# A change to a kernel

A Trainium2 kernel in raw Bass. Each change is traced through the code before it is run; then its result is given, and at the end why.

## The inputs

From the reference program:

~~~python
kernel_name = 'mk_hybrid_d1_jaxref_r8_90fca9'
~~~

The reference program's inputs, by name, type and shape:

~~~text
L0_attn_a_x: float32 [4, 1024, 128]
L0_attn_a_omega_proj_w: float32 [2016, 128]
L0_attn_a_omega_proj_b: float32 [2016]
L0_attn_a_omega_out_w: float32 [128, 64]
L0_attn_a_omega_out_b: float32 [128]
L0_attn_a_vq_proj_in_w: float32 [64, 128]
L0_attn_a_vq_proj_in_b: float32 [64]
L0_attn_a_vq_proj_out_w: float32 [128, 64]
L0_attn_a_vq_proj_out_b: float32 [128]
L0_attn_a_codebook: float32 [32, 64]
L0_attn_a_omega_mix: float32 []
L0_attn_a_vq_mix: float32 []
L0_attn_a_norm_w: float32 [128]
L0_attn_b_Wq: float32 [16, 8, 128]
L0_attn_b_bq: float32 [16, 8]
L0_attn_b_Wk: float32 [16, 8, 128]
L0_attn_b_bk: float32 [16, 8]
L0_attn_b_Wv: float32 [16, 8, 128]
L0_attn_b_bv: float32 [16, 8]
L0_attn_b_Wo: float32 [128, 128]
L0_attn_b_bo: float32 [128]
L0_ffn_router_w: float32 [8, 128]
L0_ffn_w1: float32 [8, 128, 256]
L0_ffn_w2: float32 [8, 256, 128]
~~~

## The kernel

This version passes the check below. Parts that the changes do not touch are left out, as marked.

~~~python
from contextlib import ExitStack
import concourse.bass as bass
from concourse import mybir
ALU = mybir.AluOpType
ACT = mybir.ActivationFunctionType
AX = mybir.AxisListType
F32 = mybir.dt.float32
F32R = mybir.dt.float32r
I32 = mybir.dt.int32
U32 = mybir.dt.uint32
SP, PE = mybir.EngineType.SP, mybir.EngineType.PE
P = 128
B, L, D = 4, 1024, 128
TPB = L // P
BLK = 512
NBLK = B * L // BLK
TPK = BLK // P
LNA = 4
# ... lines 19 to 23 left out
H, DH = 16, 8
HG = 4
NG = H // HG
RB = 32
STEPS = 2 * TPB
# ... lines 29 to 32 left out
C_ID, C_NMQ, C_NMK, C_IOTA, C_ONE, C_END = 0, 128, 129, 130, 162, 163
# ... lines 34 to 44 left out
RT = (2 * L + E * (P - 1)) // P
TG = 4
RGROUPS = -(-RT // TG)
PAIRS = -(-RT // 2)
GROUPS = B * NG
# ... lines 50 to 67 stand in the diff
        return "route", b - 1, kk // 10
    if g == 3 and b < B - 1 and kk in (6, 10):
# ... lines 70 to 73 left out
def max_task(s):
    G, kk = divmod(s, STEPS)
# ... lines 76 to 89 left out
def bank_order():
    AR, DR = {}, {}
# ... lines 92 to 103 left out
def hybrid_layer(nc, a, out):
    AR, DR = bank_order()
    ctx = ExitStack()
    with ctx:
        def sb(name, shape, dt=F32):
            return ctx.enter_context(nc.sbuf_tensor(name, shape, dt))
        def ps(name, shape, dt=F32):
            return ctx.enter_context(nc.psum_tensor(name, shape, dt))
        def sem(name):
            return ctx.enter_context(nc.semaphore(name))
# ... lines 114 to 118 left out
        K = sb("K", [P, NG, L], F32R)
        Q = sb("Q", [P, NG, L], F32R)
        PB = sb("PB", [P, 3, HG, BLK])
# ... lines 122 to 138 stand in the diff
        ones = sb("ones", [P, P])
        ones_r = sb("ones_r", [P, P], F32R)
        crow_r = sb("crow_r", [P, B * D], F32R)
        hb = sb("hb", [P, TPK, D])
# ... lines 143 to 149 stand in the diff
        w_om = SC[:]
        ob = SC[:, 0:1024].rearrange("p (t c) -> p t c", c=P)
# ... lines 152 to 154 left out
        qf = SC[:, 3072:4096].rearrange("p (u n) -> p u n", u=2)
# ... lines 156 to 162 left out
        pbf = PB[:].rearrange("p a j n -> p (a j n)")
        hTs = VH[:, 0:1024].rearrange("p (u n) -> p u n", u=2)
# ... lines 165 to 171 stand in the diff
        first_rows, later_rows = (hbs[:, b:b + 2].rearrange("p a i d -> p (a i d)") for b in (0, 2))
        lines_back = [v.rearrange("p (k i d) -> p k i d", k=2, d=D)
                      for v in (first_rows, SC[:, 0:2048], later_rows, first_rows)]
        hfe = hbs[:, B - 1].rearrange("p i d -> p (i d)")
# ... lines 176 to 181 stand in the diff
        ve = sb("ve", [P, LNA * TPK])
        rs = sb("rs", [P, LNA * TPK])
# ... lines 184 to 220 left out
        mxc = sb("mxc", [P, TPK, HG])
        mxr = sb("mxr", [P, TPK, HG])
# ... lines 223 to 263 left out
        misc = ps("misc", [P, BLK])
        act_banks = (six[:, 0, :], six[:, 1, :], misc[:])
        S = {n: sem(n) for n in (
            "x0_loaded", "x1_loaded", "x2_loaded", "x3_loaded", "cst_loaded", "w1_loaded", "w2_loaded",
            "wom_loaded", "vq_loaded", "attw_loaded", "wqk_loaded", "ub_loaded",
            "dve_step", "h_ready", "shift_ready", "h_scaled", "bias_loaded", "bias_turned",  "lnt_done", "ht_ready", "hlo_ready",
            "wqk_split", "pool_zeroed", "fills_done",
# ... lines 271 to 273 left out
            "cbb_ready", "a2_done", "a2_sq", "t_ready", "x1_ready",
            "empty_ready", "emptied0", "emptied1", "emptied2", "emptied3", "tri_ready", "tri_step", "rows_ready", "rows_turned", "rows_stored",
            "lgs_done", "d2_ready", "ed2_ready", "both_ready", "rank_done", "dest_ready", "tw_ready",
            "sent0", "sent1", "sent2", "sent3", "line0", "line1", "line2", "line3", "line4", "line5",
            "lines_turned", "lines_stored", "hidp_done", "rlp_done", "unitp_turned", "sqp_done", "yp_done", "yg_stored",
# ... lines 279 to 285 stand in the diff
        x_loaded = [G_(f"x{b}_loaded") for b in range(B)]
        block = ctx.enter_context(nc.Block())
        def norm_count(n):
            return NBLK // 2 + n + 1
        def ln_count(kind, n):
            return sum(LN_BLOCKS[:kind]) + n + 1
        def low_count(kind, n):
            return sum(LN_BLOCKS[1:kind]) + n + 1
# ... lines 294 to 318 left out
        def act_taken(*key):
            return G_("act_taken"), AR[key] + 1
# ... lines 321 to 335 left out
        def wait_kept(engine, f, b):
            for k in range(3):
                engine.wait_ge(G_(f"kept{k}"), 16 * RGROUPS // 3 * (sparse_index(f, b) + 1))
# ... lines 339 to 348 left out
        def _(sp):
            xv = a["x"].rearrange("b (p i) d -> p b (i d)", p=P)
            for b in range(B):
                sp.dma_start(x[:, b * L:(b + 1) * L], xv[:, b, :]).then_inc(x_loaded[b], 16)
                if b == 0:
                    sp.dma_start(cst[:], a["cst"]).then_inc(G_("cst_loaded"), 16)
            sp.dma_start(w_om, a["w_om"]).then_inc(G_("wom_loaded"), 16)
            for dst, src in ((Wout, a["woutT"]), (wpi, a["wpiT"]), (wpo, a["wpoT"]), (code, a["cb"]),
                             (row[0:1, 0, :], a["bpo"]), (row[0:1, 1, :], a["bout"]), (row[0:1, 2, :], a["bo"]),
                             (bpc[:], a["bpi"].rearrange("a n -> n a")), (bpb, a["bpi"].broadcast_to([B, VD])),
                             (mix, a["mix"].broadcast_to([P, 1])), (vqm, a["vqm"].broadcast_to([P, 1])),
                             (nwb[:], a["nw"].broadcast_to([P, D])), (bvc[:], a["bv"].rearrange("a n -> n a"))):
                sp.dma_start(dst, src).then_inc(G_("vq_loaded"), 16)
# ... lines 362 to 370 stand in the diff
                             empty.rearrange("p (o d) -> p o d", o=1).broadcast_to([P, RT, D])
                             ).then_inc(G_(f"emptied{b}"), 16)
            sp.wait_ge(G_("empty_ready"), 1)
            empty_lines(0)
            for hv in range(2):
                sp.wait_ge(G_("par_taken"), 4 * (hv + 1))
                for b in range(B):
                    sp.dma_start(Ub[hv * 32:(hv + 1) * 32, b, :],
                                 par_buf[hv][b:b + 1, :].rearrange("o (i j) -> o i j", j=OD)
                                 ).then_inc(G_("ub_loaded"), 16)
            sp.wait_ge(G_("ub_loaded"), 32 * B)
            sp.dma_start(w1s[:].rearrange("p (e h) -> p e h", e=E),
                         a["w1"].rearrange("e d h -> d e h")).then_inc(G_("w1_loaded"), 16)
# ... lines 384 to 389 stand in the diff
                if n >= 2:
                    sp.wait_ge(G_("lines_turned"), RGROUPS * (n - 1))
                for g in range(RGROUPS):
                    if n:
                        sp.wait_ge(G_(f"line{g}"), 16 * n)
                    if f and b == 0 and g == 0:
                        sp.wait_ge(G_("act_filled"), AR["exp", STEP1 - STEPS - 1, HG - 1] + 1)
                    if f and b == 0 and g == 4:
                        sp.wait_ge(G_("act_filled"), len(AR))
                    t = slice(TG * g, min(RT, TG * (g + 1)))
                    sp.dma_start(lines_in[b][:, t, :], xs[b].rearrange("(r p) d -> p r d", p=P)[:, t, :]
                                 ).then_inc(G_(f"line{g}"), 16)
            def keep_lines(f, b, g):
                n = RGROUPS * sparse_index(f, b) + g
                sp.wait_ge(G_("yg_stored"), n + 1)
                t = slice(TG * g, min(RT, TG * (g + 1)))
                sp.dma_start(yd[b].rearrange("(r p) d -> p r d", p=P)[:, t, :],
# ... lines 407 to 409 left out
            def store(b, u):
                sp.dma_start(ov[:, ds(b, 1), u, :], x[:, ds(b * L + u * BLK, BLK)]
                             .rearrange("p (o n) -> p o n", o=1)).then_inc(G_("out_stored"), 16)
            for f in range(2):
                load_lines(f, 0)
                for m in range(RGROUPS * B):
                    if m % RGROUPS == RGROUPS - 3 and m // RGROUPS + 1 < B:
# ... lines 417 to 423 stand in the diff
                    store(b, u)
            sp.wait_ge(G_("out_stored"), 16 * NBLK)
        @block.gpsimd
        def _(pl):
            pl.memset(ones[:], 1.0).then_inc(G_("fills_done"), 1)
            pl.memset(empty, 0.0).then_inc(G_("empty_ready"), 1)
            pl.wait_ge(G_("fills_done"), 1)
            pl.tensor_copy(ones_r[:], ones[:]).then_inc(G_("fills_done"), 1)
# ... lines 432 to 454 left out
            def fetch(f, b, i):
                for k in range(2):
                    pl.indirect_dma_start(lines_back[b][:, k, i, :], None, yd[b],
                                          bass.IndirectOffsetOnAxis(ap=dest[:, b, k, i:i + 1], axis=0)
                                          ).then_inc(G_(f"back{b}{i // TPK}"), 16)
# ... lines 460 to 473 left out
            def low_part(kind, n):
                pl.wait_ge(*h_copied(kind, n))
                pl.tensor_tensor(hTl[:, ds((n % 4) * BLK, BLK)], hf_block(n), hTh[:, ds((n % 4) * BLK, BLK)]
                                 .bitcast(F32), ALU.subtract).then_inc(G_("hlo_ready"), 1)
            def hf_block(n):
                return VH[:, ds(1024 + (n % 2) * BLK, BLK)]
            def early_rows(f, b):
                pl.wait_ge(G_("scale_ready"), 1)
                for c in range(TPB):
                    ins = pl.tensor_scalar(hbs[:, b, c, :], x[:, b * L + c * D:b * L + (c + 1) * D],
# ... lines 484 to 494 stand in the diff
            for n in range(6, NBLK):
                residual_add(n)
            send(0, 1)
            pl.wait_ge(G_("wqk_split"), 4)
            pl.memset(Vg[:], 0.0).then_inc(G_("pool_zeroed"), 1)
            pl.wait_ge(G_("pool_zeroed"), 1)
            pl.memset(Vg[:, :, :, :, DH:DH + 1], 1.0).then_inc(G_("pool_zeroed"), 1)
# ... lines 502 to 505 left out
            for i in range(TPK):
                fetch(0, 1, i)
            def norm_block(n):
                pl.wait_ge(G_("stats_known"), n // 2)
                pl.wait_ge(*h_turned(2, n - 1))
                for i in range(TPK):
                    c = n * TPK + i
                    ins = pl.tensor_scalar(hb[:, i, :], x[:, ds(n * BLK + i * D, D)], mv2[:, c, 0:1], rs2[:, c:c + 1],
                                           ALU.subtract, ALU.mult)
                ins.then_inc(G_("h_ready"), 1)
            def bias_block(n):
                pl.wait_ge(G_("h_ready"), norm_count(n))
                xb = x[:, ds(n * BLK, BLK)].rearrange("p (t c) -> p t c", c=D)
                pl.tensor_tensor(xb, xb, cbb[:].rearrange("p (o c) -> p o c", o=1).broadcast_to([P, TPK, D]),
                                 ALU.add).then_inc(G_("x_biased"), 1)
# ... lines 521 to 537 stand in the diff
            def mix_results(b, u, k):
                pl.wait_ge(G_(f"back{b}{u}"), 16 * TPB)
# ... lines 540 to 542 left out
                xh = x[:, ds(b * L + u * BLK, BLK)].rearrange("p (i d) -> p i d", d=D)
                mixing(pl.tensor_tensor(y, y, pw[:, b, k, half].rearrange("p (i o) -> p i o", o=1)
                                        .broadcast_to([P, TPK, D]), ALU.mult))
# ... lines 546 to 550 left out
            def minus_max(G, half):
                pl.wait_ge(G_("mx_merged"), 2 * G + half + 1)
# ... lines 553 to 561 stand in the diff
                pl.tensor_tensor(qh, turned[:], qh.bitcast(F32), ALU.add).then_inc(G_("q_shifted"), 1)
            early = Chain(pl, G_("early_step"))
# ... lines 564 to 567 left out
            def early_places(b):
                pl.wait_ge(G_("tiles_ready"), b + 1)
                early(pl.tensor_tensor(upsum[:], tilesf[:].rearrange("p (o e) -> p o e", o=1).broadcast_to([P, E, E]),
# ... lines 571 to 586 left out
                early(pl.tensor_tensor(passed[:], iota[0:1, 0:RT].rearrange("p (r o) -> p r o", o=1)
                                       .broadcast_to([1, RT, E]), ends[0:1].rearrange("p (o e) -> p o e", o=1)
                                       .broadcast_to([1, RT, E]), ALU.subtract))
# ... lines 590 to 595 left out
                pl.tensor_copy(tw[:, b, 0:RT], tef[:]).then_inc(G_("places_early"), 1)
            def mix_block(i):
# ... lines 598 to 614 stand in the diff
            for i in range(4):
# ... lines 616 to 623 stand in the diff
                    group_values(g + 1)
                minus_max(G, 1)
                if G == 0:
                    for i in range(4, 6):
                        fetch(0, 3, i)
                elif G < 4:
# ... lines 630 to 642 stand in the diff
                    minus_max(G + 1, 0)
                if g < 2 and b < B - 1:
                    low_part(2, 2 * b + 2 + g)
                    bias_block(2 * b + 2 + g)
                if g == NG - 1 and b < B - 1:
# ... lines 648 to 655 stand in the diff
                    for i in range(6, TPB):
                        fetch(0, 3, i)
                    pl.wait_ge(G_("cbb_ready"), 1)
# ... lines 659 to 664 left out
                if G == GROUPS - 1:
# ... lines 666 to 673 left out
        def _(act):
            def ht_out(kind, n, guard=None):
                act.wait_ge(*h_turned(kind, n))
# ... lines 677 to 679 left out
                bank = act_banks[AR["ln", kind, n] % ACT_BANKS] if ring else misc[:]
                act.activation(VH[:, ds(1024 + (n % 2) * BLK, BLK)], bank, ACT.Copy)
                act.activation(hTh[:, ds((n % 4) * BLK, BLK)], bank, ACT.Copy
                               ).then_inc(G_("act_taken" if ring else "ht_ready"), 1)
            def first_norm(n):
# ... lines 685 to 687 left out
                scale = rs if n >= LNA else rs2
                for i in range(TPK):
                    c = n * TPK + i
                    at = n % LNA * TPK + i
                    ins = act.activation(hbA[:, n % LNA, i, :], x[:, c * D:(c + 1) * D], ACT.Identity,
                                         bias=nms[:, c:c + 1], scale=scale[:, at:at + 1])
# ... lines 694 to 703 left out
            for c in range(8):
                act.wait_ge(G_("par_done"), c + 1)
                act.activation(par_buf[c // 4][0:B, (c % 4) * BLK:(c % 4 + 1) * BLK], big[0:B, c % 4, :], ACT.Copy
                               ).then_inc(G_("par_taken"), 1)
            def square_sums(n):
                act.wait_ge(G_("a2_done"), n + 1)
                if n:
                    act.wait_ge(G_("a2_sq"), n)
                for i in range(TPK):
# ... lines 713 to 732 stand in the diff
                act.wait_ge(G_("rows_turned"), 2 * beside_index(f, b) + u + 1)
                if f or b:
                    act.wait_ge(G_("lgs_done"), beside_index(f, b))
                act.activation(hfs[:, u * BLK:(u + 1) * BLK], rows_bank(f, b), ACT.Copy).then_inc(G_("rows_stored"), 1)
# ... lines 737 to 739 left out
            def lines_out(f, b, g):
                n = RGROUPS * sparse_index(f, b) + g
                act.wait_ge(G_("lines_turned"), n + 1)
# ... lines 743 to 745 left out
                act.activation(hTs[:, n % 2, 0:w], line_bank[:, 0:w], ACT.Copy).then_inc(G_("lines_stored"), 1)
            def result_out(f, b, g):
# ... lines 748 to 752 left out
                act.activation(ys[:, n % 3, 0:w], result_bank(n)[:, 0:w], ACT.Copy).then_inc(G_("yg_stored"), 1)
# ... lines 754 to 760 left out
            def experts(f):
                lines_out(f, 0, 0)
                for s in range(PAIRS * B):
                    b, q = divmod(s, PAIRS)
                    if q % 2 == 0 and s + 2 < PAIRS * B:
                        lines_out(f, *divmod(s // 2 + 1, RGROUPS))
                    square_pair(f, b, q)
                    if s % 2 and s >= 3:
                        result_out(f, *divmod((s - 3) // 2, RGROUPS))
# ... lines 770 to 773 left out
                            second_weight(f, route)
                    if f and s in (1, 3):
# ... lines 776 to 789 stand in the diff
                    rows_out(0, 0, u)
                square_sums(NBLK - 1)
                second_weight(0, 0)
# ... lines 793 to 801 stand in the diff
                    rows_out(1, kk // 9 + 1, (7, 8, 10, 11).index(kk) % 2)
                elif kk == 13:
                    second_weight(1, 1)
            def attention_end(e):
                if e in (2, 3):
                    act.wait_ge(G_("obt_done"), e - 1)
                    act.activation(oT2[:, (e - 2) * BLK:(e - 1) * BLK], misc[:], ACT.Copy).then_inc(G_("obt_stored"), 1)
            def taken_bank(*key):
                act.wait_ge(G_("act_filled"), AR[key] + 1)
                return act_banks[AR[key] % ACT_BANKS]
            experts_begin()
            experts(0)
            def side_task(s):
# ... lines 815 to 817 left out
                if task[0] == "v":
                    if task[1] >= 2 and task[1] % 2 == 0:
                        act.wait_ge(G_("vg_ready"), 2 * task[1])
                    act.activation(Vst[:, (task[1] % 2) * BLK:(task[1] % 2 + 1) * BLK], taken_bank(*task), ACT.Copy
                                   ).then_inc(G_("act_taken"), 1)
                elif task[0] == "proj":
                    proj_out(*task[1:])
                elif task[0] == "route":
                    act.activation(hfe[:, task[2] * BLK:(task[2] + 1) * BLK], taken_bank(*task), ACT.Copy
                                   ).then_inc(G_("act_taken"), 1)
                elif task[0] == "turn":
                    if 2 * task[1] + task[2]:
                        act.wait_ge(G_("q_shifted"), 2 * task[1] + task[2])
                    act.activation(turned[:], taken_bank(*task), ACT.Copy).then_inc(G_("act_taken"), 1)
                elif task[0] == "rows":
                    act.activation(oT2[:, task[2] * BLK:(task[2] + 1) * BLK], taken_bank(*task), ACT.Copy
                                   ).then_inc(G_("act_taken"), 1)
                else:
                    ht_out(2, task[2], lo_free(2, task[2]))
            def acc_out(i):
# ... lines 838 to 840 left out
                act.activation(accS, acc[:], ACT.Copy).then_inc(G_("acc_stored"), 1)
            for s in range(STEP0, STEP1):
# ... lines 843 to 846 left out
                for j in range(HG if s >= 0 else 0):
# ... lines 848 to 852 left out
                    act.activation(PB[:, s % 3, j, :], scores, ACT.Exp).then_inc(G_("act_taken"), 1)
# ... lines 854 to 862 left out
        def _(dve):
# ... lines 864 to 898 left out
            def ln_norm(kind, n):
                if n:
                    dve.wait_ge(*h_turned(kind, n - 1))
# ... lines 902 to 906 left out
            for n in range(0, NBLK, LNA):
                for b in range(n // 2, (n + LNA) // 2):
                    dve.wait_ge(x_loaded[b], 16)
                mean, scale = (mv, rs) if n else (mv2, rs2)
# ... lines 911 to 938 left out
            dve.tensor_scalar(hm[:], hm[:], 1.0 / L, None, ALU.mult).then_inc(G_("hm_ready"), 1)
# ... lines 940 to 976 left out
            dve.tensor_tensor(Nn[:], misc[0:OD, 0:B * OD].rearrange("p (b j) -> p b j", b=B), Nn[:],
                              ALU.subtract).then_inc(G_("nn_ready"), 1)
# ... lines 979 to 1048 left out
            def largest_two():
# ... lines 1050 to 1052 left out
                dve.tensor_tensor(d2[:], m8b[:, :, 1], m8b[:, :, 0], ALU.subtract).then_inc(G_("d2_ready"), 1)
# ... lines 1054 to 1139 left out
            def rows(f, b):
# ... lines 1141 to 1222 left out
            def attention_end(e):
                if e == 0:
                    dve.wait_ge(G_("ot_done"), 1)
                    normalise(8 * B - 1, misc[:]).then_inc(G_("o_normed"), 1)
                elif e in (3, 4):
                    dve.wait_ge(G_("wo_done"), e - 2)
                    add_output(B - 1, e - 3, misc[:]).then_inc(G_("x_added"), 1)
# ... lines 1230 to 1232 left out
            def maxima(s, i):
                t, th = divmod((s + AHEAD) % STEPS, 2)
                dst = mxp[:, th, t, 0:HG:HG - 1] if i else mxp[:, th, t, 1:HG - 1]
                dve.reduce_max(dst, taken_slot("max", s, i).rearrange("p (a n) -> p a n", a=2),
                               AX.X).then_inc(G_("max_taken"), 1)
            def merge_maxima(s, half):
                n = 2 * ((s + AHEAD) // STEPS) + half
                dve.wait_ge(*max_taken("max", s, 1))
                if n:
                    dve.wait_ge(G_("mx_ready"), n)
                tq = slice(TPK * half, TPK * (half + 1))
                dve.tensor_tensor(mxc[:], mxp[:, 0, tq], mxp[:, 1, tq], ALU.max).then_inc(G_("mx_merged"), 1)
            def normalise(i, turned):
# ... lines 1246 to 1248 left out
                dst = ob[:, TPK * u:TPK * (u + 1), HG * DH * g:HG * DH * (g + 1)]
# ... lines 1250 to 1338 left out
        def _(pe):
# ... lines 1340 to 1395 left out
            pe.wait_ge(G_("fills_done"), 2)
# ... lines 1397 to 1419 left out
            def three(dst, wh, wl, hoff, width=BLK):
                hh, hl = hTh[:, ds(hoff, width)], hTl[:, ds(hoff, width)]
                pe.matmul(dst, wh, hh, start=True, stop=False)
                pe.matmul(dst, wl, hh, start=False, stop=False)
                return pe.matmul(dst, wh, hl, start=False, stop=True)
# ... lines 1425 to 1468 left out
            def turn_lines(f, b, g):
# ... lines 1470 to 1476 left out
                ins.then_inc(G_("lines_turned"), 1)
# ... lines 1478 to 1511 left out
            def experts(f):
# ... lines 1513 to 1515 left out
                for s in range(PAIRS * B):
# ... lines 1517 to 1533 left out
                    if f and s in (0, 1, 3, 5, 6, 8):
                        attention_end((0, 1, 3, 5, 6, 8).index(s))
                    if not f and s in (33, 36):
# ... lines 1537 to 1544 stand in the diff
                        if task % 2 == 0:
                            pe.wait_ge(G_("hlo_ready"), low_count(2, task // 2))
                        if task:
                            pe.wait_ge(G_("qkp_taken"), task)
                        project(0, task, misc[:]).then_inc(G_("qkp_done"), 1)
                units_turned(f, B - 1, PAIRS - 1)
                for q in (PAIRS - 2, PAIRS - 1):
                    lines_result(f, B - 1, q)
# ... lines 1553 to 1560 stand in the diff
                pe.wait_ge(G_("cbr_taken"), 1)
                pe.matmul(misc[:, 0:D], ones[0:1, :], cbrow, start=True, stop=True).then_inc(G_("cbb_done"), 1)
                pe.wait_ge(G_("cbb_ready"), 1)
# ... lines 1564 to 1586 left out
            def attention_end(e):
                if e == 0:
                    pe.wait_ge(G_("acc_stored"), 8 * B)
                    turn_output(misc[:]).then_inc(G_("ot_done"), 1)
                elif e == 1:
                    pe.wait_ge(G_("o_normed"), 1)
                    output_transpose(0, misc[:]).then_inc(G_("obt_done"), 1)
                elif e == 2:
                    pe.wait_ge(G_("obt_stored"), 1)
                    output_transpose(1, misc[:]).then_inc(G_("obt_done"), 1)
                elif e == 3:
                    pe.wait_ge(G_("obt_stored"), 2)
                    output_times_wo(0, misc[:]).then_inc(G_("wo_done"), 1)
                elif e == 4:
                    pe.wait_ge(G_("x_added"), 1)
# ... lines 1602 to 1611 stand in the diff
                                    start=True, stop=True)
                return ins
# ... lines 1614 to 1621 left out
            def output_transpose(r, bank):
# ... lines 1623 to 1630 left out
            def free_bank(*key):
                n = AR[key]
                if n >= ACT_BANKS:
                    pe.wait_ge(G_("act_taken"), n - ACT_BANKS + 1)
# ... lines 1635 to 1640 left out
            def scores(s, j):
                G, kk = divmod(s, STEPS)
                u, t = divmod(kk, TPB)
                bank = free_bank("exp", s, j)
                if j == 0 and t == 0:
                    pe.wait_ge(G_("q_shifted"), 2 * G + u + 1)
                rows = slice(RB * j, RB * (j + 1))
                pe.matmul(bank, K[rows, G % NG, t * P:(t + 1) * P], Q[rows, G % NG, u * BLK:(u + 1) * BLK],
                          start=True, stop=True).then_inc(G_("act_filled"), 1)
            def first_pass(s, i):
# ... lines 1651 to 1657 stand in the diff
                    rows = slice(RB * j, RB * (j + 1))
                    ins = pe.matmul(slot[:, c * BLK:(c + 1) * BLK], Q[rows, G % NG, t * P:(t + 1) * P],
                                    K[rows, G % NG, th * BLK:(th + 1) * BLK], start=True, stop=True)
                ins.then_inc(G_("max_filled"), 1)
            def times_values(s, half):
                G, kk = divmod(s, STEPS)
                t = kk % TPB
                if half == 0:
                    pe.wait_ge(*act_taken("exp", s, HG - 1))
# ... lines 1667 to 1671 left out
                for j in range(HG):
                    ins = pe.matmul(acc[RB * j:RB * (j + 1), n], Vg[:, G % 2, t, j, :], PB[:, s % 3, j, n],
# ... lines 1674 to 1676 left out
            def fill_for_act(s):
# ... lines 1678 to 1680 left out
                if task[0] == "v":
                    values(task[1] % 2, free_bank(*task)).then_inc(G_("act_filled"), 1)
                elif task[0] == "turn":
# ... lines 1684 to 1691 stand in the diff
                    bank = free_bank(*task)
                    for i in range(TPK):
                        ins = pe.transpose(bank[:, i * P:(i + 1) * P], hbs[:, task[1], TPK * task[2] + i, :], ident)
                    ins.then_inc(G_("act_filled"), 1)
                elif task[0] == "rows":
                    pe.wait_ge(*max_taken("out", 8 * task[1] + 6 + task[2]))
                    output_transpose(task[2], free_bank(*task)).then_inc(G_("act_filled"), 1)
                else:
                    ln_transpose(task[1], task[2], free_bank(*task)).then_inc(G_("act_filled"), 1)
            def fill_for_max(s):
# ... lines 1702 to 1707 left out
                elif task[0] == "logits":
                    pe.wait_ge(*act_taken("route", task[1], 1))
# ... lines 1710 to 1713 left out
                else:
                    pe.wait_ge(*act_taken("rows", task[1], 1))
# ... lines 1716 to 1719 left out
            pe.wait_ge(G_("yg_stored"), RGROUPS * B)
            pe.wait_ge(G_("qkp_taken"), 4)
# ... lines 1722 to 1749 left out
            pe.wait_ge(G_("act_taken"), len(AR))
            experts(1)
def kernel(**inputs):
# ... lines 1753 to 1774 left out
    cst = np.zeros((P, C_END), np.float32)
    cst[:, :P] = np.eye(P)
    rows = np.arange(P) % RB
# ... lines 1778 to 1804 left out
~~~

## The check

Each version is built for the chip and then run in the instruction-level simulator with its race detector on. The run must end, and the outputs must be finite and agree with the reference within bounds. A version can fail by a data race, a semaphore race, a deadlock, NaN or inf, wrong values, a read of memory that it has not written, or a refusal by the build. The simulator fills memory that was never written with NaN and refuses most reads of bytes that still belong to an earlier tile.

## Change 1, to the kernel above

~~~diff
--- before.py
+++ after.py
@@ -50,18 +50,21 @@
 AHEAD = 13
 STEP0, STEP1 = -AHEAD, GROUPS * STEPS
 ACT_BANKS = 3
+PROJECT_AT = (0, 2, 6, 8)
+COPIES = 4
+SHIFT_ROWS = (3, 7)
 def act_task(s):
     if s < 0:
         k = s - STEP0
-        return ("v", k) if k < 2 else ("proj", 1, k - 2) if k < 6 else ("turn", 0, 0) if k == 10 else None
+        return ("v", k) if k < 2 else ("turn", 0, 0) if k == 10 else None
     G, kk = divmod(s, STEPS)
     b, g = divmod(G, NG)
     if kk == 5:
         return "turn", G, 1
     if kk == 13 and G + 1 < GROUPS:
         return "turn", G + 1, 0
-    if kk % 4 == 0 and G + 2 < GROUPS:
-        return "proj", G + 2, kk // 4
+    if g == 2 and b < B - 1 and kk in PROJECT_AT:
+        return "proj", b + 1, PROJECT_AT.index(kk)
     if g == 0 and b > 0 and kk in (6, 9):
         return "rows", b - 1, kk // 8
     if g == 2 and b == 1 and kk in (7, 10):
@@ -122,17 +125,18 @@
         SC = sb("SC", [P, 4096])
         VH = sb("VH", [P, 2048])
         Vg = sb("Vg", [P, 2, TPB, HG, RB])
-        tr = sb("tr", [P, 2, BLK], F32R)
+        parts = sb("parts", [P, 2, 2, BLK], F32R)
         turned = sb("turned", [P, BLK])
-        wqh = sb("wqh", [P, NG, P], F32R)
-        wql = sb("wql", [P, NG, P], F32R)
-        wkh = sb("wkh", [P, NG, P], F32R)
-        wkl = sb("wkl", [P, NG, P], F32R)
+        wqh = sb("wqh", [P, P], F32R)
+        wql = sb("wql", [P, P], F32R)
+        wkh = sb("wkh", [P, P], F32R)
+        wkl = sb("wkl", [P, P], F32R)
         wvT = sb("wvT", [P, H * DH])
         woT = sb("woT", [P, D])
         rwf = sb("rwf", [P, E])
         cst = sb("cst", [P, C_END])
-        bqk = sb("bqk", [P, 2 * NG])
+        brow = sb("brow", [1, 2, P])
+        bcol = sb("bcol", [P, 2])
         nwb = sb("nwb", [P, D])
         cbb = sb("cbb", [P, D])
         small = sb("small", [P, 64])
@@ -143,7 +147,6 @@
         hbs = sb("hbs", [P, B, TPB, D])
         tri = sb("tri", [P, P], F32R)
         ident = cst[:, C_ID:C_ID + P]
-        nmq, nmk = cst[:, C_NMQ:C_NMQ + 1], cst[:, C_NMK:C_NMK + 1]
         iota = cst[:, C_IOTA:C_ONE]
         one = cst[:, C_ONE:C_END].rearrange("p (a b c) -> p a b c", a=1, b=1)
         hTa = PB[:].rearrange("p a j n -> p (a j n)")
@@ -165,7 +168,7 @@
         ys = pbf[:, 2048:3584].rearrange("p (u n) -> p u n", u=3)
         sqs = pbf[:, 3584:5120].rearrange("p (u n) -> p u n", u=3)
         rls = pbf[:, 5120:6144].rearrange("p (u n) -> p u n", u=2)
-        hfs = tr[:].rearrange("p u n -> p (u n)").bitcast(F32)
+        hfs = parts[:, 0].rearrange("p u n -> p (u n)").bitcast(F32)
         Kf = K[:].rearrange("p g n -> p (g n)").bitcast(F32)
         Qf = Q[:].rearrange("p g n -> p (g n)").bitcast(F32)
         lines_in = [(Qf if b % 2 else Kf)[:, L:L + RT * D].rearrange("p (r d) -> p r d", d=D) for b in range(B)]
@@ -176,6 +179,7 @@
         empty = turned[:, 2 * P:3 * P]
         xs = [nc.dram_tensor(f"xs{b}", (RT * P, D), F32, kind="Internal").ap() for b in range(B)]
         yd = [nc.dram_tensor(f"yd{b}", (RT * P, D), F32, kind="Internal").ap() for b in range(B)]
+        kq = [nc.dram_tensor(f"kq{q}", (P * COPIES, L), F32, kind="Internal").ap() for q in range(2)]
         wqf = Vg[:].rearrange("p a t j r -> p (a t j r)")[:, 0:2 * NG * P]
         st = sb("st", [P, LNA * TPK, 6])
         mv = sb("mv", [P, LNA * TPK, 2])
@@ -279,7 +283,8 @@
             "scale_ready", "rows_early", "both_early", "tiles_ready", "early_step", "places_early",
             "weights_ready", "stats_known", "mix_step", "pool_mixed", "kept0", "kept1", "kept2", "back00", "back01", "back10", "back11", "back20", "back21", "back30", "back31", "mixed",
             "act_filled", "act_taken", "max_filled", "max_taken", "pv_done", "acc_stored",
-            "qkp_done", "qkp_taken", "qk_split", "high_masked", "mx_ready", "pool_step", "mx_merged", "q_shifted", "qs_ready",
+            "qkp_done", "qkp_taken", "qk_split", "high_ready", "stored_k", "stored_q", "frame_ready",
+            "loaded0", "loaded1", "loaded2", "loaded3", "mx_ready", "pool_step", "mx_merged", "q_shifted",
             "ot_done", "o_normed", "obt_done", "obt_stored", "wo_done", "x_added", "x_biased",
             "vg_ready", "out_stored", "mx_zeroed")}
         G_ = S.__getitem__
@@ -362,9 +367,13 @@
             for dst, src in ((wqf[:, 0:NG * P], a["wqs"]), (wqf[:, NG * P:2 * NG * P], a["wks"]),
                              (rwf[:], a["rwT"])):
                 sp.dma_start(dst, src).then_inc(G_("wqk_loaded"), 16)
-            for dst, src in ((wvT[:], a["wvT"]), (woT[:], a["woT"]), (bqk[:, 0:NG], a["bqs"]),
-                             (bqk[:, NG:2 * NG], a["bks"])):
+            for dst, src in ((wvT[:], a["wvT"]), (woT[:], a["woT"])):
                 sp.dma_start(dst, src).then_inc(G_("attw_loaded"), 16)
+            for q, bias in enumerate((a["bks"], a["bqs"])):
+                for g in range(NG):
+                    rows = bias.rearrange("(o j r) g -> o g j r", o=1, r=RB)[:, g, :, 0:DH]
+                    sp.dma_start(brow[0:1, q, 32 * g:32 * (g + 1)].rearrange("o (j d) -> o j d", d=DH), rows
+                                 ).then_inc(G_("attw_loaded"), 16)
             sp.dma_start(om_bias[:], a["b_om"].rearrange("o (i j) -> (o i) j", j=OD)).then_inc(G_("bias_loaded"), 16)
             def empty_lines(b):
                 sp.dma_start(xs[b].rearrange("(r p) d -> p r d", p=P),
@@ -384,6 +393,36 @@
             sp.dma_start(w2s[:], a["w2"].rearrange("e (c h) d -> h (e c) d", c=CH)).then_inc(G_("w2_loaded"), 16)
             for b in range(1, B):
                 empty_lines(b)
+            sp.wait_ge(G_("fills_done"), 1)
+            for q, fill in enumerate((ones[:], empty)):
+                sp.dma_start(kq[q].rearrange("(p k) (a n) -> p k a n", k=COPIES, n=P)[:, COPIES - 1],
+                             fill.rearrange("p (o n) -> p o n", o=1).broadcast_to([P, L // P, P])
+                             ).then_inc(G_("frame_ready"), 16)
+            def store_parts(b, task):
+                q, u = task % 2, task // 2
+                sp.wait_ge(G_("qk_split"), 4 * b + task + 1)
+                if b and task == 0:
+                    for g in range(NG):
+                        sp.wait_ge(G_(f"loaded{g}"), 32 * b)
+                rows = kq[q].rearrange("(p k) n -> p k n", k=COPIES)[:, :, u * BLK:(u + 1) * BLK]
+                high = parts[:, q, 0:1, :].bitcast(F32).broadcast_to([P, 2, BLK])
+                stored = G_("stored_q") if q else G_("stored_k")
+                sp.dma_start(rows[:, 0:2] if q else rows[:, 0:3:2], high).then_inc(stored, 16)
+                low = 2 if q else 1
+                sp.dma_start(rows[:, low:low + 1], parts[:, q, 1:2, :].bitcast(F32)).then_inc(stored, 16)
+            def load_slot(b, g):
+                if b == 0 and g == 0:
+                    sp.wait_ge(G_("frame_ready"), 32)
+                if g == 0:
+                    sp.wait_ge(G_("stored_k"), 64 * (b + 1))
+                    sp.wait_ge(G_("stored_q"), 64 * (b + 1))
+                if b:
+                    sp.wait_ge(G_("act_filled"), AR["exp", STEPS * (NG * (b - 1) + g + 1) - 1, HG - 1] + 1)
+                elif g:
+                    sp.wait_ge(G_("lines_turned"), RGROUPS * B)
+                for q, tile in enumerate((Kf, Qf)):
+                    sp.dma_start(tile[:, g * L:(g + 1) * L], kq[q][P * g:P * (g + 1), :]
+                                 ).then_inc(G_(f"loaded{g}"), 16)
             def load_lines(f, b):
                 n = sparse_index(f, b)
                 sp.wait_ge(G_(f"sent{b}"), 16 * SEND * (f + 1))
@@ -417,7 +456,20 @@
                         load_lines(f, m // RGROUPS + 1)
                     if m:
                         keep_lines(f, *divmod(m - 1, RGROUPS))
+                    if f == 0 and m in (20, 21, 22):
+                        for task in ((0,), (1, 2), (3,))[m - 20]:
+                            store_parts(0, task)
+                        if m == 22:
+                            load_slot(0, 0)
                 keep_lines(f, B - 1, RGROUPS - 1)
+                if f == 0:
+                    for g in range(1, NG):
+                        load_slot(0, g)
+                    for b in range(1, B):
+                        for task in range(4):
+                            store_parts(b, task)
+                        for g in range(NG):
+                            load_slot(b, g)
             for b in range(B):
                 for u in range(2):
                     sp.wait_ge(G_("mixed"), mixed_count(1, b, u))
@@ -484,11 +536,13 @@
                                            mv[:, c, 0:1], rs[:, c:c + 1], ALU.subtract, ALU.mult)
                     if c % TPK == TPK - 1:
                         ins.then_inc(G_("rows_early"), 1)
-            wq4 = wqf.rearrange("p (a g c) -> p a g c", a=2, g=NG)
+            wq4 = wqf.rearrange("p (a h r) -> p a h r", a=2, r=RB)
             for s, (hi, lo) in enumerate(((wqh, wql), (wkh, wkl))):
-                pl.tensor_copy(hi[:], wq4[:, s]).then_inc(G_("wqk_split"), 1)
+                whole = wq4[:, s, :, 0:DH]
+                hi, lo = (v[:].rearrange("p (h d) -> p h d", d=DH) for v in (hi, lo))
+                pl.tensor_copy(hi, whole).then_inc(G_("wqk_split"), 1)
                 pl.wait_ge(G_("wqk_split"), 2 * s + 1)
-                pl.tensor_tensor(lo[:], wq4[:, s], hi[:].bitcast(F32), ALU.subtract).then_inc(G_("wqk_split"), 1)
+                pl.tensor_tensor(lo, whole, hi.bitcast(F32), ALU.subtract).then_inc(G_("wqk_split"), 1)
             for n in range(6):
                 residual_add(n)
             send(0, 0)
@@ -521,17 +575,17 @@
             def group_values(g):
                 v = Vst.rearrange("p (t h d) -> p t h d", t=TPB, d=DH)[:, :, HG * g:HG * (g + 1), :]
                 pl.tensor_tensor(Vg[:, g % 2, :, :, 0:DH], v, one.broadcast_to([P, TPB, HG, DH]), ALU.mult).then_inc(G_("vg_ready"), 1)
-            def split_out(G, task):
-                if G == 0:
+            def split_out(b, task):
+                if b == 0:
                     pl.wait_ge(G_("qkp_taken"), task + 1)
                 else:
-                    pl.wait_ge(*act_taken("proj", G, task))
-                dst = (Q if task % 2 else K)[:, G % NG, (task // 2) * BLK:(task // 2 + 1) * BLK]
-                mask = nmq if task % 2 else nmk
-                pl.tensor_tensor(tr[:, task % 2, :], qf[:, task % 2, :], mask.broadcast_to([P, BLK]), ALU.mult
-                                 ).then_inc(G_("high_masked"), 1)
-                pl.wait_ge(G_("high_masked"), 4 * G + task + 1)
-                pl.tensor_tensor(dst, qf[:, task % 2, :], tr[:, task % 2, :].bitcast(F32), ALU.add
+                    pl.wait_ge(*act_taken("proj", b, task))
+                q, n = task % 2, 2 * b + task // 2
+                if n:
+                    pl.wait_ge(G_("stored_q") if q else G_("stored_k"), 32 * n)
+                pl.tensor_copy(parts[:, q, 0, :], qf[:, q, :]).then_inc(G_("high_ready"), 1)
+                pl.wait_ge(G_("high_ready"), 4 * b + task + 1)
+                pl.tensor_tensor(parts[:, q, 1, :], qf[:, q, :], parts[:, q, 0, :].bitcast(F32), ALU.subtract
                                  ).then_inc(G_("qk_split"), 1)
             link = Chain(pl, G_("pool_step"))
             mixing = Chain(pl, G_("mix_step"))
@@ -553,9 +607,10 @@
                 mh = MX.rearrange("p t (j r) -> p t j r", r=RB)
                 if G == 0 and half == 0:
                     pl.wait_ge(G_("mx_zeroed"), 1)
-                link(pl.tensor_scalar(mh[:, :, :, 24].bitcast(F32R), mxc[:], -1.0, None, ALU.mult))
-                link(pl.tensor_tensor(mxr[:], mxc[:], mh[:, :, :, 24], ALU.add))
-                pl.tensor_scalar(mh[:, :, :, 25], mxr[:], -1.0, None, ALU.mult).then_inc(G_("mx_ready"), 1)
+                high, low = (mh[:, :, :, r] for r in SHIFT_ROWS)
+                link(pl.tensor_scalar(high.bitcast(F32R), mxc[:], -1.0, None, ALU.mult))
+                link(pl.tensor_tensor(mxr[:], mxc[:], high, ALU.add))
+                pl.tensor_scalar(low, mxr[:], -1.0, None, ALU.mult).then_inc(G_("mx_ready"), 1)
             def shift_queries(G, half):
                 pl.wait_ge(*act_taken("turn", G, half))
                 qh = Q[:, G % NG, half * BLK:(half + 1) * BLK]
@@ -598,17 +653,14 @@
                 mix_results(2 + i // 4, i // 2 % 2, i % 2)
             low_part(2, 0)
             low_part(2, 1)
-            for i in range(TPK, TPB):
-                fetch(0, 1, i)
             for t in range(4):
                 split_out(0, t)
+                fetch(0, 1, TPK + t)
             fetch_batch(0, 2)
             pl.memset(MX, 0.0).then_inc(G_("mx_zeroed"), 1)
             pl.wait_ge(*act_taken("v", 1))
             pl.wait_ge(G_("pool_zeroed"), 2)
             group_values(0)
-            for t in range(4):
-                split_out(1, t)
             minus_max(0, 0)
             shift_queries(0, 0)
             fetch_start(0, 3)
@@ -616,8 +668,9 @@
                 fetch(0, 3, i)
             for G in range(GROUPS):
                 b, g = divmod(G, NG)
-                if G + 2 < GROUPS:
-                    split_out(G + 2, 0)
+                project = g == 2 and b < B - 1
+                if project:
+                    split_out(b + 1, 0)
                 if g < NG - 1:
                     if G:
                         pl.wait_ge(G_("pv_done"), STEPS * G)
@@ -630,13 +683,14 @@
                     mix_block(3 * G - 3)
                 if G == NG + 2:
                     early_rows(1, 0)
-                if G + 2 < GROUPS:
-                    split_out(G + 2, 1)
+                if project:
+                    split_out(b + 1, 1)
                 shift_queries(G, 1)
                 if g < 2 and b < B - 1:
                     norm_block(2 * b + 2 + g)
-                if G + 2 < GROUPS:
-                    split_out(G + 2, 2)
+                if project:
+                    split_out(b + 1, 2)
+                    split_out(b + 1, 3)
                 if 0 < G < 4:
                     mix_block(3 * G - 2)
                 if G + 1 < GROUPS:
@@ -648,8 +702,6 @@
                     pl.wait_ge(*act_taken("v", 2 * b + 3))
                     pl.wait_ge(G_("pv_done"), STEPS * G)
                     group_values(0)
-                if G + 2 < GROUPS:
-                    split_out(G + 2, 3)
                 if G + 1 < GROUPS:
                     shift_queries(G + 1, 0)
                 if G == 0:
@@ -713,20 +765,17 @@
                     ins = act.activation(sqA[:, i * D:(i + 1) * D], bank_a2(n)[:, i * P:(i + 1) * P], ACT.Square,
                                          accum_out=ssq[:, n * TPK + i:n * TPK + i + 1])
                 ins.then_inc(G_("a2_sq"), 1)
-            bqs = small[:, 8:8 + NG]
-            def proj_out(G, task):
-                n = 4 * G + task
+            def proj_out(b, task):
+                n, q = 4 * b + task, task % 2
                 if n >= 2:
                     act.wait_ge(G_("qk_split"), n - 1)
-                g, q = G % NG, task % 2
-                bias = bqs[:, g:g + 1] if q else bqk[:, NG + g:NG + g + 1]
-                if G == 0:
+                if b == 0:
                     act.wait_ge(G_("qkp_done"), task + 1)
                     bank = misc[:]
                 else:
-                    bank = taken_bank("proj", G, task)
-                act.activation(qf[:, q, :], bank, ACT.Identity, bias=bias, scale=DH ** -0.5 if q else 1.0
-                               ).then_inc(G_("act_taken" if G else "qkp_taken"), 1)
+                    bank = taken_bank("proj", b, task)
+                act.activation(qf[:, q, :], bank, ACT.Identity, bias=bcol[:, q:q + 1], scale=DH ** -0.5 if q else 1.0
+                               ).then_inc(G_("act_taken" if b else "qkp_taken"), 1)
             def lo_free(kind, n):
                 return G_("hlo_ready"), low_count(kind, n) - 2
             def rows_out(f, b, u):
@@ -776,14 +825,16 @@
                         attention_end(2 + s // 2)
                     if not f and s in (33, 36):
                         ht_out(2, (s - 33) // 3)
-                    elif not f and s in (41, 43, 45, 46):
-                        proj_out(0, (41, 43, 45, 46).index(s))
+                    elif not f and s in (38, 39, 40, 41):
+                        proj_out(0, s - 38)
                 result_out(f, B - 1, RGROUPS - 1)
             def experts_begin():
                 for n in range(NBLK - 1):
                     square_sums(n)
                 act.wait_ge(G_("cbr_done"), 1)
                 act.activation(cbrow, misc[0:1, 256:256 + D], ACT.Copy).then_inc(G_("cbr_taken"), 1)
+                for q in range(2):
+                    act.activation(bcol[:, q:q + 1], misc[:, 384 + q:385 + q], ACT.Copy, scale=DH ** -0.5 if q else 1.0)
                 act.wait_ge(G_("cbb_done"), 1)
                 act.activation(cbb[:], misc[:, 0:D], ACT.Copy).then_inc(G_("cbb_ready"), 1)
                 for u in range(2):
@@ -793,9 +844,7 @@
                 for u in range(2):
                     rows_out(0, 1, u)
                 second_weight(0, 1)
-                act.wait_ge(G_("attw_loaded"), 64)
-                act.activation(bqs, bqk[:, 0:NG], ACT.Copy, scale=DH ** -0.5).then_inc(G_("qs_ready"), 1)
-                act.wait_ge(G_("qs_ready"), 1)
+                act.wait_ge(G_("cbb_ready"), 1)
                 act.wait_ge(G_("ub_loaded"), 32 * B)
             def routed_late(kk):
                 if kk in (7, 8, 10, 11):
@@ -1537,8 +1586,8 @@
                         if s == 36:
                             pe.wait_ge(*h_copied(2, 0))
                         ln_transpose(2, (s - 33) // 3, misc[:]).then_inc(G_("lnt_done"), 1)
-                    elif not f and s in (41, 43, 45, 46):
-                        task = (41, 43, 45, 46).index(s)
+                    elif not f and s in (38, 39, 40, 41):
+                        task = s - 38
                         if task == 0:
                             pe.wait_ge(*h_copied(2, 1))
                             pe.wait_ge(G_("wqk_split"), 4)
@@ -1553,8 +1602,10 @@
             def experts_begin():
                 for n in range(NBLK - 1):
                     second_rows(n)
-                pe.wait_ge(G_("attw_loaded"), 64)
+                pe.wait_ge(G_("attw_loaded"), 16 * (2 + 2 * NG))
                 pe.wait_ge(G_("vq_loaded"), 13 * 16)
+                for q in range(2):
+                    pe.matmul(misc[:, 384 + q:385 + q], brow[0:1, q, :], ones[0:1, 0:1], start=True, stop=True)
                 pe.matmul(misc[0:1, 256:256 + D], bvc[:], woT[:], start=True, stop=False)
                 pe.matmul(misc[0:1, 256:256 + D], ones[0:1, 0:1], row[0:1, 2, :], start=False, stop=True
                           ).then_inc(G_("cbr_done"), 1)
@@ -1602,10 +1653,9 @@
                     output_times_wo(1, misc[:]).then_inc(G_("wo_done"), 1)
                 elif e == 5:
                     pe.wait_ge(G_("x_added"), 2)
-            def project(G, task, bank):
+            def project(b, task, bank):
                 wh, wl = ((wkh, wkl), (wqh, wql))[task % 2]
-                g, block = G % NG, 2 * (G // NG) + task // 2
-                return three(bank, wh[:, g, :], wl[:, g, :], (block % 4) * BLK)
+                return three(bank, wh[:], wl[:], ((2 * b + task // 2) % 4) * BLK)
             def values(r, bank):
                 for i in range(TPK):
                     ins = pe.matmul(bank[:, i * P:(i + 1) * P], hf[:, r, i * P:(i + 1) * P], wvT[:],
@@ -1651,7 +1701,7 @@
                 G, kk = divmod(s + AHEAD, STEPS)
                 t, th = divmod(kk, 2)
                 if kk == 0 and i == 0:
-                    pe.wait_ge(G_("qk_split"), 4 * G + 4)
+                    pe.wait_ge(G_(f"loaded{G % NG}"), 32 * (G // NG + 1))
                 slot = free_slot("max", s, i)
                 for c in range(2):
                     j = (HG - 1) * c if i else 1 + c
@@ -1684,8 +1734,8 @@
                     pe.wait_ge(*mx_taken(*task[1:]))
                     turn_maxima(free_bank(*task)).then_inc(G_("act_filled"), 1)
                 elif task[0] == "proj":
-                    if task[2] in (0, 2) and task[1] % NG == 0:
-                        pe.wait_ge(G_("hlo_ready"), low_count(2, 2 * (task[1] // NG) + task[2] // 2))
+                    if task[2] in (0, 2):
+                        pe.wait_ge(G_("hlo_ready"), low_count(2, 2 * task[1] + task[2] // 2))
                     project(*task[1:], free_bank(*task)).then_inc(G_("act_filled"), 1)
                 elif task[0] == "route":
                     pe.wait_ge(*rows_known(1, task[1], task[2]))
~~~

### Trace

1. The hunks in order.
- Constants and `act_task`: "proj" moves from every group to `g == 2`, `kk in (0, 2, 6, 8)`, keyed by batch.
- Buffers: `tr` becomes `parts` [P,2,2,512]. The four weight halves shrink to [P,P]. `bqk` becomes `brow` and `bcol`.
- `nmq`/`nmk` go, and `hfs` now aliases `parts[:, 0]`. DRAM `kq` and new semaphores are added.
- SP: `brow` loads, frame DMAs, `store_parts`, `load_slot`.
- Pool: compact weight split, new `split_out`, `SHIFT_ROWS` (3, 7), moved split calls.
- ACT: `proj_out` by batch, `bcol` copies out of `misc[:, 384:386]`, s = 38..41.
- PE: two bias matmuls into `misc`, `project` by batch, and `first_pass` waits on `loaded{g}`.

2. Space. `parts` adds 4096 B and the four weight tiles lose 4*1536 = 6144 B. `brow` costs 1024 B on every partition, `bqk` returns 32 B and `bcol` takes 8 B. The net is -1048 B, so SBUF does not grow.

3. Does the layout still give hi*hi + lo*hi + hi*lo + shift? The compact channel is h*8+d = 32g+8j+d. `kq` row 4p+k puts group g in rows 128g..128g+127, at partition 32j+4d+k.
K: `rows[:, 0:3:2]` fills k = 0, 2 with the high part and `low = 1` fills k = 1. Q: high in 0, 1 and low in 2.
k = 3 holds ones for K and zeros for Q. Rows 3 and 7 are k = 3 of d = 0 and 1, exactly `SHIFT_ROWS`. The remaining k = 3 rows multiply one by zero. The arithmetic holds.

4. Bias and weights. `bias...[:, g, :, 0:DH]` is [1,4,8] and lands in `brow[32g + 8j + d]`, the same compact order. `wq4[:, s, :, 0:DH]` is [P,16,8], viewed the same way in `hi`. Ten DMAs give 160, and PE waits `16 * (2 + 2 * NG)` = 160. The bias matmul is [1,128] by [1,1] into [128,1], a legal fp32 shape.

5. Store and load counts. Each `store_parts` adds 32 to its semaphore: two tasks per q make 64 per batch, and `load_slot` waits `64 * (b + 1)`.
Does `split_out` overwrite `parts` too early? At n = 1 it waits 32, at n = 2 it waits 64, at n = 7 it waits 224: every earlier store of that q has landed. No later store of that q can have been issued, since it needs the split itself, so increments cannot be confused.
`store_parts(b, 0)` waits `loaded{g}` >= 32b, so earlier reads of `kq` are over. `frame_ready` 32 precedes the first load on SP.

6. Are K/Q slots free when loaded? Slot 0 in batch 0 lies below `lines_in`, which starts at column L. Slots 1..3 wait `lines_turned` = RGROUPS*B. For b = 1, g = 0 the wait is the last "exp" score of G = 0. PE completes matmuls in program order, so the first pass and the scores are finished, and `q_shifted` was already met before those scores. This closes.

7. Deadlock, first batch. SP at m = 20 needs `yg_stored` 20, which is ACT s = 41 `result_out`; that call precedes `proj_out(0, 3)`. `proj_out(0, 3)` waits `qk_split` 2, and splits 0 and 1 need no store. Split 2 needs store 0 at m = 20, split 3 needs store 1 at m = 21. The chain moves. Part of PE's loop body is left out, so the order of `turn_lines` against s = 38 cannot be read.

8. Deadlock, middle batch. At G = 2 the splits follow proj at kk 0, 2, 6, 8. ACT task 2 (n = 6) waits `qk_split` 5, which is split 0. Split 2 waits store 0, which waits split 0 and the batch-0 loads. `loaded0` = 64 is wanted by PE at G = 3, kk 3, after all four splits. The last projection, b = 3, sits in G = 10. No cycle appears.

9. Now `misc` in `experts_begin`. PE writes `misc[:, 384 + q:385 + q]`, then the `cbr` group into `misc[0:1, 256:384]`, which increments `cbr_done`. `first_mm` clears bits, not data, so columns 384 and 385 keep the biases. ACT's wait on `cbr_done` covers them, because matmuls finish in order.

10. What releases PE after that? ACT runs `act.activation(cbrow, misc[0:1, 256:256 + D], ACT.Copy).then_inc(G_("cbr_taken"), 1)` and only then the two copies `act.activation(bcol[:, q:q + 1], misc[:, 384 + q:385 + q], ...)`, which increment nothing.
PE has `pe.wait_ge(G_("cbr_taken"), 1)` followed by `pe.matmul(misc[:, 0:D], ones[0:1, :], cbrow, start=True, ...)`. Thus `cbr_taken` = 1 is reached before the bias copies have read.
Is there another order? `cbb_done` is ACT's wait after the copies and holds ACT, not PE. `cbb_ready` comes later still. Nothing makes the matmul wait for the copies.

11. Do they touch the same memory? `misc` is [P, 512] fp32, one 2 KiB bank. The matmul writes columns 0..127 on all 128 partitions; the copies read columns 384 and 385 on all 128. The bytes differ, but bank and all four quadrants are the same. The Trainium skill's PSUM page says a TensorE write and a ScalarE read on one bank and quadrant at once collide even on disjoint columns, and that the guard must be by bank. The copies issue directly behind the increment that frees PE, so overlap is the natural schedule. Previously ACT's only read of that stretch was the one carrying `cbr_taken`, so there was no such pair.

12. Remaining places. `bcol` as a bias is covered by ACT's own `cbb_ready` wait, whose increment comes from a later ACT instruction. `hfs` is rewritten in `routed_late`; its f = 1 placement is partly left out, but the last `parts` store precedes loads that PE has awaited. The frame source `empty` is awaited by `empty_ready`, `ones` by `fills_done`.

13. Weighing. Layout, counts and slot reuse hold. The one open pair is PE's `misc[:, 0:D]` matmul against ACT's `bcol` reads: a bank conflict early in the run, ordered by nothing. The forecast is a data race on PSUM. The doubt is whether disjoint columns of a bank are reported; if not, the version would likely pass.

Verdict before the run: it fails with a data race (chance of passing: 31 in 100).

### Result

The version was refused by the build.

~~~text
ValueError: Your last dimension for in_bks ap.ap=[[128, 4], [4, 8]] isn't contiguous! This results in O(n) DMAs for 1 element each. Fix or silence with `dma_start(..., allow_slow_non_contiguous=True)` or `with nc.allow_non_contiguous_dma(reason=...)`, which add [1, 1] padding
  line 1852, in kernel: hybrid_layer(nc, aps, res)
  line 353, in hybrid_layer: @block.sync
  line 375, in _: sp.dma_start(brow[0:1, q, 32 * g:32 * (g + 1)].rearrange("o (j d) -> o j d", d=DH), rows
~~~

## Trying a fix

The message refuses the source of the `brow` load: `ap=[[128, 4], [4, 8]]` is `in_bks`. The bias is [P, NG], so with `g` fixed, `r` steps NG = 4 elements and `j` steps RB*NG = 128. The new `[:, g, :, 0:DH]` slice therefore has no contiguous last dimension; step 4 checked only order and shape. `bqs` repeats it. The repair tried here uses contiguous loads and the reordering on chip. Each bias is loaded as one 512-element row into `parts[0:1, 1]`, idle until `split_out(0, 1)`, and Pool compacts it into `brow`. This needs no larger tile. Four loads make `attw_loaded` 64, and PE waits for both copies. Separately, step 11's unordered bank access is mended by putting the `bcol` copies before the copy that raises `cbr_taken`.

~~~diff
--- before.py
+++ after.py
@@ -284,5 +284,5 @@
             "weights_ready", "stats_known", "mix_step", "pool_mixed", "kept0", "kept1", "kept2", "back00", "back01", "back10", "back11", "back20", "back21", "back30", "back31", "mixed",
             "act_filled", "act_taken", "max_filled", "max_taken", "pv_done", "acc_stored",
-            "qkp_done", "qkp_taken", "qk_split", "high_ready", "stored_k", "stored_q", "frame_ready",
+            "qkp_done", "qkp_taken", "qk_split", "high_ready", "stored_k", "stored_q", "frame_ready", "brow_ready",
             "loaded0", "loaded1", "loaded2", "loaded3", "mx_ready", "pool_step", "mx_merged", "q_shifted",
             "ot_done", "o_normed", "obt_done", "obt_stored", "wo_done", "x_added", "x_biased",
@@ -371,8 +371,6 @@
                 sp.dma_start(dst, src).then_inc(G_("attw_loaded"), 16)
             for q, bias in enumerate((a["bks"], a["bqs"])):
-                for g in range(NG):
-                    rows = bias.rearrange("(o j r) g -> o g j r", o=1, r=RB)[:, g, :, 0:DH]
-                    sp.dma_start(brow[0:1, q, 32 * g:32 * (g + 1)].rearrange("o (j d) -> o j d", d=DH), rows
-                                 ).then_inc(G_("attw_loaded"), 16)
+                sp.dma_start(parts[0:1, 1, q, :].bitcast(F32), bias.rearrange("(o p) g -> o (p g)", o=1)
+                             ).then_inc(G_("attw_loaded"), 16)
             sp.dma_start(om_bias[:], a["b_om"].rearrange("o (i j) -> (o i) j", j=OD)).then_inc(G_("bias_loaded"), 16)
             def empty_lines(b):
@@ -537,4 +535,9 @@
                     if c % TPK == TPK - 1:
                         ins.then_inc(G_("rows_early"), 1)
+            pl.wait_ge(G_("attw_loaded"), 64)
+            for q in range(2):
+                pl.tensor_copy(brow[0:1, q, :].rearrange("o (g j d) -> o g j d", j=HG, d=DH),
+                               parts[0:1, 1, q, :].bitcast(F32).rearrange("o (j r g) -> o g j r", r=RB, g=NG)[:, :, :, 0:DH]
+                               ).then_inc(G_("brow_ready"), 1)
             wq4 = wqf.rearrange("p (a h r) -> p a h r", a=2, r=RB)
             for s, (hi, lo) in enumerate(((wqh, wql), (wkh, wkl))):
@@ -833,7 +836,7 @@
                     square_sums(n)
                 act.wait_ge(G_("cbr_done"), 1)
-                act.activation(cbrow, misc[0:1, 256:256 + D], ACT.Copy).then_inc(G_("cbr_taken"), 1)
                 for q in range(2):
                     act.activation(bcol[:, q:q + 1], misc[:, 384 + q:385 + q], ACT.Copy, scale=DH ** -0.5 if q else 1.0)
+                act.activation(cbrow, misc[0:1, 256:256 + D], ACT.Copy).then_inc(G_("cbr_taken"), 1)
                 act.wait_ge(G_("cbb_done"), 1)
                 act.activation(cbb[:], misc[:, 0:D], ACT.Copy).then_inc(G_("cbb_ready"), 1)
@@ -1603,5 +1606,6 @@
                 for n in range(NBLK - 1):
                     second_rows(n)
-                pe.wait_ge(G_("attw_loaded"), 16 * (2 + 2 * NG))
+                pe.wait_ge(G_("attw_loaded"), 64)
+                pe.wait_ge(G_("brow_ready"), 2)
                 pe.wait_ge(G_("vq_loaded"), 13 * 16)
                 for q in range(2):
~~~

Both bias loads are now contiguous, and source element 128j + 4d + g still reaches `brow` element 32g + 8j + d. The `parts` row is reused only after `qkp_taken`, which follows PE's use of `brow`. One semaphore is added and no buffer grows. The Pool wait depends only on early SP loads. The main risk is a second fault that the build refusal hid, in the DRAM layout, left-out waits or the new schedule. Chance of passing: 62 in 100.

The patched version passed the check.

The pass confirms the contiguous loads with Pool's reordering; the patched version was not run on a chip. It cures the fault for the check and keeps the change's layout. It gives up some freedom: Pool now waits for `attw_loaded` before splitting the weights, and PE waits for Pool. By the printed code the copies could also stand after that split. The moved `bcol` copies were not tested alone, so the run does not prove that they were needed.

## Why change 1 failed

In raw Bass, as here, `dma_start` raises on a source whose last dimension has more than one element and a step greater than 1, unless the kernel allows it explicitly. The check shows in the message; the Trainium skill's DMA page gives the ground: a strided last dimension lowers to one descriptor per element and should be rearranged. Before the change, `(bqk[:, 0:NG], a["bqs"])` read whole rows, whose last dimension is contiguous.

On a chip. The build refuses this version, so no program exists and nothing reaches a chip.

The trace in hindsight. Step 4 went wrong. It quoted `bias...[:, g, :, 0:DH]`, checked the shape [1,4,8] and the order of channels, and took the DMA as legal without working out its strides.

Steps 9 to 11 describe a pair that the printed code leaves open: `cbr_taken` frees PE's `misc[:, 0:D]` matmul before the two `bcol` copies. The failing version never ran, so no run showed this as a race. Step 13 was wrong to take this pair as the one thing left open: the build refused the version first, and whether the race detector would report the pair stays untested. The patched version has no such pair, since it puts the copies in front of the increment. By the bank rule in step 11 the hazard is likely real, but it comes second to the build.

To carry over. When a change slices a rearranged DRAM tensor in a `dma_start` of a raw Bass kernel, write out the [step, count] list of the source: a last dimension of more than one element with a step greater than 1 is refused by this builder unless explicitly allowed, even where shape and order are right.
